# A change to a kernel

A Trainium2 kernel in raw Bass. Each change is traced through the code before it is run; then its result is given, and at the end why.

## The inputs

From the reference program:

~~~python
kernel_name = 'mk_cond_resid_d2_seqx_r8_7426c0'
~~~

The reference program's inputs, by name, type and shape:

~~~text
x: float32 [64, 32, 512]
itok_B_0_7: int32 [64]
itok_B_4_50: int32 [64]
L0_cond_W: float32 [512, 512]
L0_cond_Wr: float32 [8, 512]
L0_cond_A: float32 [8, 16, 512]
L0_cond_B: float32 [8, 512, 16]
L1_cond_A: float32 [64, 512, 16]
L1_cond_B: float32 [64, 16, 512]
~~~

## The kernel

This version passes the check below.

~~~python
from contextlib import ExitStack
import concourse.bass as bass
from concourse import mybir
P = 128
F32 = mybir.dt.float32
F32R = mybir.dt.float32r
BF16 = mybir.dt.bfloat16
I32 = mybir.dt.int32
U32 = mybir.dt.uint32
ALU = mybir.AluOpType
ACT = mybir.ActivationFunctionType
LANG_BIAS = 5.0
SCALING0 = 32.0 / 16.0
WARM = 6
def two_block_kernel(nc, x, adapter_id, adapter_list, language_id, w, aw, b0, a1, b1, out, *, tokens_per_batch,
                     experts, rank, adapters):
    _, NB, K, TB = x.shape
    D = K * P
    AWN = aw.shape[2]
    H = experts * rank
    TILES = TB // P
    BPG = P // rank
    GT = BPG * tokens_per_batch
    GPB = TB // GT
    NG = NB * GPB
    CW = 32
    CT = P // CW
    BPT = CW // rank
    NT = BPT * tokens_per_batch
    assert H == P and GPB == 2 and K == 4 and TILES == 4 and TILES // 2 * AWN <= 512
    SLOTS = 2 * GPB
    with ExitStack() as ctx:
        def sb(name, shape, dt=F32):
            return ctx.enter_context(nc.sbuf_tensor(name, shape, dt))
        def psum(name):
            return ctx.enter_context(nc.psum_tensor(name, [P, 512], F32))
        def sem(name):
            return ctx.enter_context(nc.semaphore(name))
        xs = sb("xs", [P, NB, K, TB])
        x_hi, x_lo = sb("x_hi", [P, 2, K, TB], F32R), sb("x_lo", [P, 2, K, TB], F32R)
        ws = sb("ws", [P, K, K, P])
        w_hi, w_lo = sb("w_hi", [P, K, K, P], F32R), sb("w_lo", [P, K, K, P], F32R)
        aws = sb("aws", [P, K, AWN])
        b0s = sb("b0s", [P, D])
        b0_hi, b0_lo = sb("b0_hi", [P, D], F32R), sb("b0_lo", [P, D], F32R)
        rows = sb("rows", [P, SLOTS, D])
        b1s = sb("b1s", [P, NG, BPG * rank, K])
        a1_ops = sb("a1_ops", [P, SLOTS, 2, D], F32R)
        a1_hi, a1_rest = sb("a1_hi", [P, GPB, D], F32R), sb("a1_rest", [P, GPB, D])
        logits = sb("logits", [P, TILES, experts])
        top = sb("top", [P, TILES, 8])
        top_at = sb("top_at", [P, TILES, 8], U32)
        gap = sb("gap", [P, TILES])
        gap_exp = sb("gap_exp", [P, TILES])
        denom = sb("denom", [P, TILES])
        inv = sb("inv", [P, TILES])
        weight = sb("weight", [P, TILES, 2])
        picked = sb("picked", [P, TILES, 2, experts])
        picked_w = sb("picked_w", [P, TILES, 2, experts])
        gate = sb("gate", [P, TILES, experts])
        gated = sb("gated", [P, TILES, H])
        gt_hi, gt_lo = sb("gt_hi", [P, TB], F32R), sb("gt_lo", [P, TB], F32R)
        down = sb("down", [P, GPB, GT])
        down_ops = sb("down_ops", [P, SLOTS, 2, GT], F32R)
        zeros = sb("zeros", [P, 512], BF16)
        table_warm = sb("table_warm", [P, 1])
        ident = sb("ident", [P, P])
        own_batch = sb("own_batch", [P, BPG])
        own_in_half = sb("own_in_half", [P, BPG // 2])
        expert_no = sb("expert_no", [P, experts])
        part_no = sb("part_no", [P, 1], I32)
        rank_no = sb("rank_no", [P, 1], I32)
        adapter_ids = sb("adapter_ids", [P, NG], I32)
        adapter_row = sb("adapter_row", [1, NG * BPG], I32)
        row_wrap = sb("row_wrap", [1, NG * BPG], I32)
        row_wrapped = sb("row_wrapped", [1, NG * BPG], I32)
        row_clamped = sb("row_clamped", [1, NG * BPG], I32)
        wrap = sb("wrap", [P, NG], I32)
        wrapped = sb("wrapped", [P, NG], I32)
        clamped = sb("clamped", [P, NG], I32)
        row_at = sb("row_at", [P, NG], I32)
        language_ids = sb("language_ids", [P, NB, TILES], I32)
        is_language = sb("is_language", [P, NB, TILES, experts])
        bias = sb("bias", [P, NB, TILES, experts])
        main = [psum(f"main{i}") for i in range(4)]
        aw_ps = [psum(f"aw_ps{i}") for i in range(2)]
        side = [psum(f"side{i}") for i in range(2)]
        adapter_loaded, language_loaded = sem("adapter_loaded"), sem("language_loaded")
        x0_loaded = [sem(f"x0_loaded{c}") for c in range(K)]
        x_loaded = [None] + [sem(f"x_loaded{t}") for t in range(1, NB)]
        w_loaded = [sem(f"w_loaded{c}") for c in range(K)]
        aw_loaded = [sem("aw_loaded0"), sem("aw_loaded_rest")]
        b0_loaded = sem("b0_loaded")
        rows_loaded = [sem(f"rows_loaded{g}") for g in range(NG)]
        b1_loaded = [sem(f"b1_loaded{g}") for g in range(NG)]
        stored = sem("stored")
        const_step, const_ready = sem("const_step"), sem("const_ready")
        x_lo_ready, a1_lo_ready, w_lo_ready = sem("x_lo_ready"), sem("a1_lo_ready"), sem("w_lo_ready")
        w_hi_ready, b0_hi_ready = sem("w_hi_ready"), sem("b0_hi_ready")
        x_hi_ready, a1_hi_ready, a1_packed = sem("x_hi_ready"), sem("a1_hi_ready"), sem("a1_packed")
        gt_hi_ready, down_hi_ready = sem("gt_hi_ready"), sem("down_hi_ready")
        exp_ready = sem("exp_ready")
        zeros_ready, w0_hi_ready, w0_lo_ready = sem("zeros_ready"), sem("w0_hi_ready"), sem("w0_lo_ready")
        b0_lo_ready = sem("b0_lo_ready")
        x0_lo_ready, x1_ready = sem("x0_lo_ready"), sem("x1_ready")
        gt_lo_ready = sem("gt_lo_ready")
        down_ready, down_lo_ready = sem("down_ready"), sem("down_lo_ready")
        pads_ready = sem("pads_ready")
        gap_ready, gated_ready = sem("gap_ready"), sem("gated_ready")
        x2_ready, row_at_ready, row_clamped_ready = sem("x2_ready"), sem("row_at_ready"), sem("row_clamped_ready")
        vector_step = sem("vector_step")
        aw_done, base_done, lora_done = sem("aw_done"), sem("base_done"), sem("lora_done")
        gt_done, down_done, up_done = sem("gt_done"), sem("down_done"), sem("up_done")
        PARTS = K * GPB
        up_banks = main[2:] + side[:1] + aw_ps + side[:1] + aw_ps
        EARLY = 5
        last_banks = main + side + aw_ps
        last_x1_banks = [main[K - 1], aw_ps[0]]
        halves = [slice(0, P // 2), slice(P // 2, P)]
        def packed(g):
            return g // GPB < NB - 1
        def h_parts(u):
            if u == 0:
                banks, n = [side[1], side[0]] + aw_ps, 1
            else:
                banks, n = aw_ps, TILES // 2
            return [(slice(i * n, (i + 1) * n), bank[:, 0:n * AWN].rearrange("p (j n) -> p j n", j=n))
                    for i, bank in enumerate(banks)]
        block = ctx.enter_context(nc.Block())
        @block.sync
        def _(sp):
            for c in range(K):
                sp.dma_start(xs[:, 0, c, :], x[:, 0, c, :]).then_inc(x0_loaded[c], 16)
            sp.dma_start(ws[:, 0], w[:, 0]).then_inc(w_loaded[0], 16)
            sp.dma_start(ws[:, 1], w[:, 1]).then_inc(w_loaded[1], 16)
            sp.dma_start(adapter_ids[:], adapter_id).then_inc(adapter_loaded, 16)
            sp.dma_start(adapter_row[:], adapter_list).then_inc(adapter_loaded, 16)
            sp.dma_start(language_ids[:], language_id.rearrange("p (t j) -> p t j", t=NB)).then_inc(language_loaded, 16)
            sp.dma_start(ws[:, 2], w[:, 2]).then_inc(w_loaded[2], 16)
            sp.dma_start(b0s[:], b0).then_inc(b0_loaded, 16)
            sp.dma_start(ws[:, 3], w[:, 3]).then_inc(w_loaded[3], 16)
            sp.dma_start(xs[:, 1], x[:, 1]).then_inc(x_loaded[1], 16)
            def load_b1(g):
                _, ids = nc.values_load_multi_w_load_instructions(
                    row_clamped[0:1, g * BPG:(g + 1) * BPG], engines=[mybir.EngineType.SP], min_val=0,
                    max_val=adapters - 1, skip_runtime_bounds_check_because="VectorE clamped them")
                for b, adapter in enumerate(ids):
                    sp.dma_start(b1s[:, g, b * rank:(b + 1) * rank],
                                 b1[bass.ds(adapter, 1)].rearrange("a p (r k) -> p (a r) k", k=K))\
                      .then_inc(b1_loaded[g], 16)
            sp.wait_ge(row_clamped_ready, 1)
            for t in range(NB):
                for g in range(t * GPB, (t + 1) * GPB):
                    load_b1(g)
                if t + 2 < NB:
                    sp.dma_start(xs[:, t + 2], x[:, t + 2]).then_inc(x_loaded[t + 2], 16)
            for t in range(NB - 1):
                for c in range(K):
                    sp.wait_ge(x2_ready, t * PARTS + (c + 1) * GPB)
                    sp.dma_start(out[:, t, c, :], xs[:, t, c, :]).then_inc(stored, 16)
            for s in range(GPB):
                n = slice(s * GT, (s + 1) * GT)
                for c in range(2, K + 1, 2):
                    sp.wait_ge(x2_ready, (NB - 1) * PARTS + s * K + c)
                    sp.dma_start(out[:, NB - 1, c - 2:c, n], xs[:, NB - 1, c - 2:c, n]).then_inc(stored, 16)
            sp.wait_ge(stored, 16 * (K * (NB - 1) + GPB * K // 2))
        @block.gpsimd
        def _(pool):
            nc.gpsimd.iota(part_no[:], [[0, 1]], base=0, channel_multiplier=1).then_inc(const_ready, 1)
            nc.gpsimd.iota(expert_no[:], [[1, experts]], base=0, channel_multiplier=0,
                           allow_small_or_imprecise_dtypes=True).then_inc(const_ready, 1)
            nc.gpsimd.memset(ident[:], 0.0).then_inc(const_step, 1)
            nc.gpsimd.memset(own_batch[:], 1.0).then_inc(const_step, 1)
            pool.wait_ge(const_step, 2)
            nc.gpsimd.affine_select(out=ident[:], in_=ident[:], compare_op=ALU.not_equal, fill=1.0, base=0,
                                    pattern=[[-1, P]], channel_multiplier=1).then_inc(const_ready, 1)
            nc.gpsimd.affine_select(out=own_batch[:], in_=own_batch[:], compare_op=ALU.is_ge, fill=0.0, base=0,
                                    pattern=[[-rank, BPG]], channel_multiplier=1).then_inc(const_step, 1)
            pool.wait_ge(const_step, 3)
            nc.gpsimd.affine_select(out=own_batch[:], in_=own_batch[:], compare_op=ALU.is_ge, fill=0.0,
                                    base=rank - 1, pattern=[[rank, BPG]],
                                    channel_multiplier=-1).then_inc(const_ready, 1)
            def gather(g):
                if g >= SLOTS:
                    pool.wait_ge(a1_hi_ready, g - SLOTS + 1)
                    pool.wait_ge(a1_lo_ready, g - SLOTS + 1)
                nc.gpsimd.indirect_dma_start(
                    rows[:, g % SLOTS], None, a1,
                    bass.IndirectOffsetOnAxis(ap=row_at[:, g:g + 1], axis=0)).then_inc(rows_loaded[g], 16)
            def split_a1(g):
                pool.wait_ge(a1_hi_ready, g + 1)
                if g >= SLOTS:
                    pool.wait_ge(up_done, PARTS * (g // GPB - 1))
                s = g % SLOTS
                if packed(g):
                    if g >= GPB:
                        pool.wait_ge(a1_packed, g - GPB + 1)
                    hi, lo = a1_hi[:, g % GPB], a1_rest[:, g % GPB]
                else:
                    hi, lo = a1_ops[:, s, 0], a1_ops[:, s, 1]
                nc.gpsimd.tensor_tensor(lo, rows[:, s], hi.bitcast(F32), ALU.subtract).then_inc(a1_lo_ready, 1)
            for c in range(1, K):
                pool.wait_ge(w_hi_ready, c)
                nc.gpsimd.tensor_tensor(w_lo[:, c], ws[:, c], w_hi[:, c].bitcast(F32),
                                        ALU.subtract).then_inc(w_lo_ready, 1)
            pool.wait_ge(row_at_ready, 1)
            for g in range(GPB):
                gather(g)
            for t in range(1, NB + 1):
                if t < NB:
                    for c in range(K):
                        pool.wait_ge(x_hi_ready, t * K + c + 1)
                        if t >= 2 and c == 0:
                            pool.wait_ge(base_done, (t - 1) * K)
                        nc.gpsimd.tensor_tensor(x_lo[:, t % 2, c], xs[:, t, c], x_hi[:, t % 2, c].bitcast(F32),
                                                ALU.subtract).then_inc(x_lo_ready, 1)
                if t == 1:
                    for g in range(GPB, SLOTS):
                        gather(g)
                for g in range((t - 1) * GPB, t * GPB):
                    split_a1(g)
                    if g >= 1 and g - 1 + SLOTS < NG:
                        gather(g - 1 + SLOTS)
        @block.scalar
        def _(act):
            act.dma_start(aws[:, 0], aw[:, 0]).then_inc(aw_loaded[0], 16)
            act.dma_start(aws[:, 1:], aw[:, 1:]).then_inc(aw_loaded[1], 16)
            act.wait_ge(zeros_ready, 1)
            nc.scalar.activation(table_warm[:], zeros[:, 0:1], ACT.Exp)
            def round_hi(dst, src, ready):
                nc.scalar.activation(dst, src, ACT.Copy).then_inc(ready, 1)
            def w_half(c):
                act.wait_ge(w_loaded[c], 16)
                round_hi(w_hi[:, c], ws[:, c], w_hi_ready)
            def x_half(t, c):
                if t == 0:
                    act.wait_ge(x0_loaded[c], 16)
                elif c == 0:
                    act.wait_ge(x_loaded[t], 16)
                    if t >= 2:
                        act.wait_ge(base_done, (t - 1) * K)
                round_hi(x_hi[:, t % 2, c], xs[:, t, c], x_hi_ready)
            def a1_half(g):
                act.wait_ge(rows_loaded[g], 16)
                if g >= SLOTS:
                    act.wait_ge(up_done, PARTS * (g // GPB - 1))
                s = g % SLOTS
                if packed(g):
                    if g >= GPB:
                        act.wait_ge(a1_lo_ready, g - GPB + 1)
                    round_hi(a1_hi[:, g % GPB], rows[:, s], a1_hi_ready)
                else:
                    round_hi(a1_ops[:, s, 0], rows[:, s], a1_hi_ready)
            def pack_a1(g):
                act.wait_ge(a1_lo_ready, g + 1)
                s = g % SLOTS
                for h, own in enumerate(halves):
                    nc.scalar.activation(a1_ops[own, s, h], a1_hi[own, g % GPB], ACT.Copy)
                    last = nc.scalar.activation(a1_ops[halves[1 - h], s, h], a1_rest[own, g % GPB], ACT.Copy)
                last.then_inc(a1_packed, 1)
            def exp_gap(u):
                act.wait_ge(gap_ready, u + 1)
                nc.scalar.activation(gap_exp[:], gap[:], ACT.Exp).then_inc(exp_ready, 1)
            def gt_half(u):
                act.wait_ge(gt_done, u + 1)
                if u >= 1:
                    act.wait_ge(lora_done, u * K)
                round_hi(gt_hi[:], side[1][:], gt_hi_ready)
            def down_half(g):
                act.wait_ge(down_ready, g + 1)
                if g >= SLOTS:
                    act.wait_ge(up_done, PARTS * (g // GPB - 1))
                s = g % SLOTS
                if packed(g):
                    for to in (0, 1):
                        for h, own in enumerate(halves):
                            last = nc.scalar.activation(down_ops[halves[h ^ to], s, h, 0:GT // 2],
                                                        down[own, g % GPB, 0:GT // 2], ACT.Copy)
                        last.then_inc(down_hi_ready, 1)
                else:
                    round_hi(down_ops[:, s, 0], down[:, g % GPB], down_hi_ready)
            for c in range(K):
                x_half(0, c)
            for c in range(1, K):
                w_half(c)
            act.wait_ge(b0_loaded, 16)
            round_hi(b0_hi[:], b0s[:], b0_hi_ready)
            exp_gap(0)
            for c in range(K):
                x_half(1, c)
            gt_half(0)
            for t in range(NB - 1):
                if t == 0:
                    for g in range(GPB):
                        a1_half(g)
                    for g in range(GPB):
                        pack_a1(g)
                exp_gap(t + 1)
                for g in range(t * GPB, (t + 1) * GPB):
                    down_half(g)
                gt_half(t + 1)
                for g in range((t + 1) * GPB, (t + 2) * GPB):
                    a1_half(g)
                if t + 2 < NB:
                    for c in range(K):
                        x_half(t + 2, c)
                    for g in range((t + 1) * GPB, (t + 2) * GPB):
                        pack_a1(g)
            for g in range((NB - 1) * GPB, NG):
                down_half(g)
        @block.vector
        def _(dve):
            steps = [0]
            def then_wait(instruction):
                steps[0] += 1
                instruction.then_inc(vector_step, 1)
                dve.wait_ge(vector_step, steps[0])
            def split_lo(dst, src, hi, ready):
                nc.vector.tensor_tensor(dst, src, hi.bitcast(F32), ALU.subtract).then_inc(ready, 1)
            def top_two(u):
                dve.wait_ge(aw_done, u + 1)
                for j, h in h_parts(u):
                    last = nc.vector.tensor_tensor(logits[:, j], h[:, :, H:AWN], bias[:, u, j], ALU.add)
                then_wait(last)
                for j in range(TILES):
                    last = nc.vector.max(top[:, j], logits[:, j])
                then_wait(last)
                nc.vector.tensor_tensor(gap[:], top[:, :, 1], top[:, :, 0], ALU.subtract).then_inc(gap_ready, 1)
            def pick():
                for j in range(TILES):
                    last = nc.vector.max_index(top_at[:, j], top[:, j], logits[:, j])
                then_wait(last)
                then_wait(nc.vector.tensor_tensor(
                    picked[:], top_at[:, :, 0:2].unsqueeze(3).broadcast_to([P, TILES, 2, experts]),
                    expert_no[:].unsqueeze(1).unsqueeze(1).broadcast_to([P, TILES, 2, experts]), ALU.is_equal))
            def gate_h(u):
                dve.wait_ge(exp_ready, u + 1)
                then_wait(nc.vector.tensor_scalar(denom[:], gap_exp[:], 1.0, None, ALU.add))
                then_wait(nc.vector.reciprocal(inv[:], denom[:]))
                nc.vector.tensor_scalar(weight[:, :, 0], inv[:], SCALING0, None, ALU.mult)
                then_wait(nc.vector.scalar_tensor_tensor(weight[:, :, 1], gap_exp[:], SCALING0, inv[:],
                                                         ALU.mult, ALU.mult))
                then_wait(nc.vector.tensor_tensor(
                    picked_w[:], picked[:], weight[:].unsqueeze(3).broadcast_to([P, TILES, 2, experts]), ALU.mult))
                then_wait(nc.vector.tensor_tensor(gate[:], picked_w[:, :, 0], picked_w[:, :, 1], ALU.add))
                if u >= 1:
                    dve.wait_ge(gt_done, u)
                for j, h in h_parts(u):
                    last = nc.vector.tensor_tensor(
                        gated[:, j].rearrange("p j (e r) -> p j e r", e=experts),
                        h[:, :, 0:H].rearrange("p j (e r) -> p j e r", e=experts),
                        gate[:, j].unsqueeze(3).broadcast_to([P, j.stop - j.start, experts, rank]), ALU.mult)
                    if j.stop in (TILES // 2, TILES):
                        last.then_inc(gated_ready, 1)
            def add_x1(t, c):
                dve.wait_ge(lora_done, t * K + c + 1)
                nc.vector.tensor_tensor(xs[:, t, c], main[c][:], xs[:, t, c], ALU.add).then_inc(x1_ready, 1)
            def add_x1_last(s):
                n = slice(s * GT, (s + 1) * GT)
                dve.wait_ge(lora_done, NB * K + s)
                nc.vector.tensor_tensor(xs[:, NB - 1, K - 1, n], last_x1_banks[s][:, 0:GT], xs[:, NB - 1, K - 1, n],
                                        ALU.add).then_inc(x1_ready, 1)
            def mask_down(g):
                dve.wait_ge(down_done, g + 1)
                tiles, own = (CT // 2, own_in_half) if packed(g) else (CT, own_batch)
                spread = [P, tiles, BPT, tokens_per_batch]
                nc.vector.tensor_tensor(
                    down[:, g % GPB, 0:tiles * NT].rearrange("p (j b n) -> p j b n", j=tiles, b=BPT),
                    side[g % 2][:, 0:NT].rearrange("p (b n) -> p b n", b=BPT).unsqueeze(1).broadcast_to(spread),
                    own[:].rearrange("p (j b) -> p j b", j=tiles).unsqueeze(3).broadcast_to(spread),
                    ALU.mult).then_inc(down_ready, 1)
            def down_rest(g):
                s = g % SLOTS
                if packed(g):
                    dve.wait_ge(down_hi_ready, 2 * g + 1)
                    for h, own in enumerate(halves):
                        last = nc.vector.tensor_tensor(
                            down_ops[own, s, h, GT // 2:], down[own, g % GPB, 0:GT // 2],
                            down_ops[own, s, h, 0:GT // 2].bitcast(F32), ALU.subtract)
                    last.then_inc(down_lo_ready, 1)
                else:
                    dve.wait_ge(down_hi_ready, NG - GPB + g + 1)
                    split_lo(down_ops[:, s, 1], down[:, g % GPB], down_ops[:, s, 0], down_lo_ready)
            def gt_rest(u):
                dve.wait_ge(gt_hi_ready, u + 1)
                split_lo(gt_lo[:], side[1][:], gt_hi[:], gt_lo_ready)
            def add_x2_last(s, c):
                n = slice(s * GT, (s + 1) * GT)
                dve.wait_ge(up_done, (NB - 1) * PARTS + s * K + c + 1)
                nc.vector.tensor_tensor(xs[:, NB - 1, c, n], last_banks[s * K + c][:, 0:GT], xs[:, NB - 1, c, n],
                                        ALU.add).then_inc(x2_ready, 1)
            def add_x2(t, parts):
                def one(i, part):
                    c, s = divmod(i, GPB)
                    to = xs[:, t, c, s * GT:(s + 1) * GT].rearrange("p (h n) -> p h n", h=2)
                    return nc.vector.tensor_tensor(
                        to, up_banks[i][:].rearrange("p (h q n) -> p h q n", h=2, q=2)[:, :, part], to, ALU.add)
                for i in parts:
                    dve.wait_ge(up_done, t * PARTS + i + 1)
                    last = one(i, 0)
                then_wait(last)
                for i in parts:
                    one(i, 1).then_inc(x2_ready, 1)
            nc.vector.memset(zeros[:], 0.0).then_inc(zeros_ready, 1)
            for c in range(K):
                dve.wait_ge(x_hi_ready, c + 1)
                split_lo(x_lo[:, 0, c], xs[:, 0, c], x_hi[:, 0, c], x0_lo_ready)
            dve.wait_ge(w_loaded[0], 16)
            nc.vector.tensor_copy(w_hi[:, 0], ws[:, 0]).then_inc(w0_hi_ready, 1)
            dve.wait_ge(w0_hi_ready, 1)
            split_lo(w_lo[:, 0], ws[:, 0], w_hi[:, 0], w0_lo_ready)
            dve.wait_ge(const_ready, 2)
            dve.wait_ge(adapter_loaded, 32)
            then_wait(nc.vector.tensor_scalar(rank_no[:], part_no[:], rank - 1, None, ALU.bitwise_and))
            then_wait(nc.vector.tensor_scalar(wrap[:], adapter_ids[:], 0.0, float(adapters), ALU.is_lt, ALU.mult))
            then_wait(nc.vector.tensor_tensor(wrapped[:], wrap[:], adapter_ids[:], ALU.add))
            then_wait(nc.vector.tensor_scalar(clamped[:], wrapped[:], 0.0, float(adapters - 1), ALU.max, ALU.min))
            nc.vector.scalar_tensor_tensor(row_at[:], clamped[:], float(rank), rank_no[:].broadcast_to([P, NG]),
                                           ALU.mult, ALU.add).then_inc(row_at_ready, 1)
            then_wait(nc.vector.tensor_scalar(row_wrap[:], adapter_row[:], 0.0, float(adapters), ALU.is_lt, ALU.mult))
            then_wait(nc.vector.tensor_tensor(row_wrapped[:], row_wrap[:], adapter_row[:], ALU.add))
            nc.vector.tensor_scalar(row_clamped[:], row_wrapped[:], 0.0, float(adapters - 1), ALU.max,
                                    ALU.min).then_inc(row_clamped_ready, 1)
            dve.wait_ge(language_loaded, 16)
            then_wait(nc.vector.tensor_tensor(
                is_language[:].rearrange("p t j e -> p (t j) e"),
                language_ids[:].rearrange("p t j -> p (t j)").unsqueeze(2).broadcast_to([P, NB * TILES, experts]),
                expert_no[:].unsqueeze(1).broadcast_to([P, NB * TILES, experts]), ALU.is_equal))
            then_wait(nc.vector.tensor_scalar(bias[:], is_language[:], LANG_BIAS, None, ALU.mult))
            for h in range(2):
                nc.vector.memset(down_ops[halves[1 - h], :, h, GT // 2:].bitcast(F32), 0.0).then_inc(pads_ready, 1)
            dve.wait_ge(b0_hi_ready, 1)
            split_lo(b0_lo[:], b0s[:], b0_hi[:], b0_lo_ready)
            top_two(0)
            pick()
            gate_h(0)
            gt_rest(0)
            dve.wait_ge(const_ready, 4)
            then_wait(nc.vector.tensor_tensor(own_in_half[:], own_batch[:, 0:BPG // 2], own_batch[:, BPG // 2:],
                                              ALU.add))
            for t in range(NB):
                more = t + 1 < NB
                for c in range(K):
                    if c == 2 and t >= 1:
                        add_x2(t - 1, range(EARLY, PARTS))
                    if c == (K - 1 if t else 1) and more:
                        top_two(t + 1)
                    if more or c < K - 1:
                        add_x1(t, c)
                if more:
                    pick()
                    for g in range(t * GPB, (t + 1) * GPB):
                        mask_down(g)
                    gate_h(t + 1)
                    for g in range(t * GPB, (t + 1) * GPB):
                        down_rest(g)
                    gt_rest(t + 1)
                    for i in range(0, EARLY, 2):
                        add_x2(t, range(i, min(i + 2, EARLY)))
            add_x1_last(0)
            mask_down(NG - 2)
            add_x1_last(1)
            down_rest(NG - 2)
            mask_down(NG - 1)
            for i in range(GPB * K):
                if i == 2:
                    down_rest(NG - 1)
                add_x2_last(*divmod(i, K))
        @block.tensor
        def _(pe):
            def base(t, c):
                if c == 0:
                    pe.wait_ge(w0_hi_ready, 1)
                else:
                    pe.wait_ge(w_hi_ready, c)
                if t >= 1:
                    if c < 2:
                        pe.wait_ge(x1_ready, (t - 1) * K + c + 1)
                    else:
                        pe.wait_ge(x2_ready, (t - 1) * PARTS + c - 1)
                base_products(t, c, main[c][:], slice(0, TB))
            def base_products(t, c, out_ap, n):
                s = t % 2
                for k in range(K):
                    if c == 0:
                        pe.wait_ge(x_hi_ready, t * K + k + 1)
                    nc.tensor.matmul(out_ap, w_hi[:, c, k], x_hi[:, s, k, n], start=(k == 0), stop=False)
                if c == 0:
                    pe.wait_ge(w0_lo_ready, 1)
                else:
                    pe.wait_ge(w_lo_ready, c)
                for k in range(K):
                    nc.tensor.matmul(out_ap, w_lo[:, c, k], x_hi[:, s, k, n], start=False, stop=False)
                for k in range(K):
                    if t == 0 and c == 0:
                        pe.wait_ge(x0_lo_ready, k + 1)
                    elif c == 0:
                        pe.wait_ge(x_lo_ready, (t - 1) * K + k + 1)
                    last = nc.tensor.matmul(out_ap, w_hi[:, c, k], x_lo[:, s, k, n], start=False, stop=False)
                last.then_inc(base_done, 1)
            def lora(t, c):
                if c == 0:
                    pe.wait_ge(gt_hi_ready, t + 1)
                    pe.wait_ge(b0_hi_ready, 1)
                    pe.wait_ge(b0_lo_ready, 1)
                    pe.wait_ge(gt_lo_ready, t + 1)
                lora_products(c, main[c][:], slice(0, TB))
            def lora_products(c, out_ap, n):
                m = slice(c * P, (c + 1) * P)
                nc.tensor.matmul(out_ap, b0_hi[:, m], gt_hi[:, n], start=False, stop=False)
                nc.tensor.matmul(out_ap, b0_lo[:, m], gt_hi[:, n], start=False, stop=False)
                nc.tensor.matmul(out_ap, b0_hi[:, m], gt_lo[:, n], start=False, stop=True).then_inc(lora_done, 1)
            def base_last(s):
                pe.wait_ge(x2_ready, (NB - 2) * PARTS + (K - 2 if s == 0 else PARTS - 1))
                base_products(NB - 1, K - 1, last_x1_banks[s][:, 0:GT], slice(s * GT, (s + 1) * GT))
            def lora_last(s):
                lora_products(K - 1, last_x1_banks[s][:, 0:GT], slice(s * GT, (s + 1) * GT))
            def aw_product(u, j, k):
                h = [h[:, j - js.start] for js, h in h_parts(u) if js.start <= j < js.stop][0]
                return nc.tensor.matmul(h, xs[:, u, k, j * P:(j + 1) * P], aws[:, k], start=(k == 0), stop=(k == K - 1))
            def aw_first():
                for k in range(K):
                    if k <= 1:
                        pe.wait_ge(aw_loaded[k], 16)
                    pe.wait_ge(x0_loaded[k], 16)
                    for j in range(TILES):
                        last = aw_product(0, j, k)
                last.then_inc(aw_done, 1)
            def aw_tiles(u):
                pe.wait_ge(x_loaded[u], 16)
                pe.wait_ge(gated_ready, u * 2)
                if u >= 2:
                    pe.wait_ge(x2_ready, (u - 1) * PARTS)
                for j in range(TILES):
                    for k in range(K):
                        last = aw_product(u, j, k)
                last.then_inc(aw_done, 1)
            def gt_transposes(u):
                pe.wait_ge(gated_ready, u * 2 + 1)
                if u == 0:
                    pe.wait_ge(const_ready, 3)
                else:
                    pe.wait_ge(down_ready, u * GPB)
                for j in range(TILES):
                    if j == TILES // 2:
                        pe.wait_ge(gated_ready, u * 2 + 2)
                    last = nc.tensor.transpose(side[1][:, j * P:(j + 1) * P], gated[:, j], ident[:])
                last.then_inc(gt_done, 1)
            def down_part(g, k):
                t, s = g // GPB, g % GPB
                if t == NB - 1 and k == K - 1:
                    pe.wait_ge(x1_ready, NB * K + s)
                else:
                    pe.wait_ge(x1_ready, t * K + k + 1)
                if k == 0:
                    pe.wait_ge(b1_loaded[g], 16 * BPG)
                    if s == 1:
                        pe.wait_ge(gt_lo_ready, t + 1)
                    elif t >= 1:
                        pe.wait_ge(x2_ready, t * PARTS)
                for j in range(CT):
                    n = s * GT + j * NT
                    last = nc.tensor.matmul(side[s][j * CW:(j + 1) * CW, 0:NT], b1s[:, g, j * CW:(j + 1) * CW, k],
                                            xs[:, t, k, n:n + NT], start=(k == 0), stop=(k == K - 1),
                                            tile_position=(0, j * CW))
                if k == K - 1:
                    last.then_inc(down_done, 1)
            def up(t, i):
                bank = up_banks[i]
                c, s = divmod(i, GPB)
                g, a = t * GPB + s, (t * GPB + s) % SLOTS
                if i < GPB:
                    pe.wait_ge(a1_packed, g + 1)
                    pe.wait_ge(down_hi_ready, 2 * g + 2)
                    pe.wait_ge(down_lo_ready, g + 1)
                    pe.wait_ge(pads_ready, 2)
                if bank in main:
                    pe.wait_ge(x1_ready, t * K + main.index(bank) + 1)
                if i >= EARLY:
                    pe.wait_ge(x2_ready, t * PARTS + up_banks.index(bank) + 1)
                for h in range(2):
                    last = nc.tensor.matmul(bank[:, h * GT:(h + 1) * GT], a1_ops[:, a, h, c * P:(c + 1) * P],
                                            down_ops[:, a, h], start=True, stop=True)
                last.then_inc(up_done, 1)
            def up_last(s, c):
                g, a, m = NG - GPB + s, (NG - GPB + s) % SLOTS, slice(c * P, (c + 1) * P)
                bank = last_banks[s * K + c]
                if c == 0:
                    pe.wait_ge(a1_lo_ready, g + 1)
                    pe.wait_ge(down_hi_ready, NG - GPB + g + 1)
                nc.tensor.matmul(bank[:, 0:GT], a1_ops[:, a, 0, m], down_ops[:, a, 0], start=True, stop=False)
                nc.tensor.matmul(bank[:, 0:GT], a1_ops[:, a, 1, m], down_ops[:, a, 0], start=False, stop=False)
                if c == 0:
                    pe.wait_ge(down_lo_ready, g + 1)
                nc.tensor.matmul(bank[:, 0:GT], a1_ops[:, a, 0, m], down_ops[:, a, 1], start=False, stop=True)\
                  .then_inc(up_done, 1)
            pe.wait_ge(zeros_ready, 1)
            for _ in range(WARM):
                nc.tensor.matmul(main[0][:], zeros[:, 0:P], zeros[:], start=True, stop=True)
            aw_first()
            base(0, 0)
            base(0, 1)
            base(0, 2)
            gt_transposes(0)
            base(0, 3)
            for c in range(K):
                if c == 1:
                    aw_tiles(1)
                lora(0, c)
            for t in range(NB - 1):
                for k in range(K - 1):
                    down_part(t * GPB, k)
                    down_part(t * GPB + 1, k)
                down_part(t * GPB, K - 1)
                down_part(t * GPB + 1, K - 1)
                base(t + 1, 0)
                gt_transposes(t + 1)
                base(t + 1, 1)
                for i in range(EARLY):
                    up(t, i)
                lora(t + 1, 0)
                lora(t + 1, 1)
                base(t + 1, 2)
                for i in range(EARLY, PARTS):
                    up(t, i)
                lora(t + 1, 2)
                if t + 2 < NB:
                    base(t + 1, 3)
                    aw_tiles(t + 2)
                    lora(t + 1, 3)
            base_last(0)
            lora_last(0)
            for k in range(K - 1):
                down_part(NG - 2, k)
            base_last(1)
            down_part(NG - 2, K - 1)
            lora_last(1)
            for k in range(K):
                down_part(NG - 1, k)
            for i in range(GPB * K):
                up_last(*divmod(i, K))
def kernel(x, itok_B_0_7, itok_B_4_50, L0_cond_W, L0_cond_Wr, L0_cond_A, L0_cond_B, L1_cond_A, L1_cond_B):
    import numpy as np
    import concourse.bacc as bacc
    from concourse.bass_utils import run_bass_kernel_spmd
    x, w, wr, a0, b0, a1, b1 = (np.asarray(v) for v in (
        x, L0_cond_W, L0_cond_Wr, L0_cond_A, L0_cond_B, L1_cond_A, L1_cond_B))
    adapter, language = np.asarray(itok_B_4_50), np.asarray(itok_B_0_7)
    B, T, D = x.shape
    E, R, _ = a0.shape
    NA = a1.shape[0]
    K, TB = D // P, 512
    NB = B * T // TB
    arrays = {
        "x_t": x.reshape(NB, TB, K, P).transpose(3, 0, 2, 1),
        "adapter_id": np.repeat(adapter.reshape(-1, P // R).T, R, axis=0),
        "adapter_list": adapter.reshape(1, B),
        "language_id": np.repeat(language.reshape(-1, P // T).T, T, axis=0),
        "w_t": w.reshape(K, P, K, P).transpose(3, 0, 2, 1),
        "aw_t": np.concatenate([a0.reshape(E * R, D), wr]).T.reshape(K, P, -1).transpose(1, 0, 2),
        "b0_t": b0.transpose(0, 2, 1).reshape(E * R, D),
        "a1_t": a1.transpose(0, 2, 1).reshape(NA * R, D),
        "b1_t": b1.reshape(NA, R, K, P).transpose(0, 3, 1, 2).reshape(NA, P, R * K),
    }
    arrays = {k: np.ascontiguousarray(v) for k, v in arrays.items()}
    nc = bacc.Bacc("TRN2", target_bir_lowering=False, num_devices=1)
    aps = [nc.dram_tensor(k, v.shape, mybir.dt.from_np(v.dtype), kind="ExternalInput").ap() for k, v in arrays.items()]
    out = nc.dram_tensor("out_t", arrays["x_t"].shape, F32, kind="ExternalOutput").ap()
    two_block_kernel(nc, *aps, out, tokens_per_batch=T, experts=E, rank=R, adapters=NA)
    r = run_bass_kernel_spmd(nc, [arrays], core_ids=[0])
    return r.results[0]["out_t"].transpose(1, 3, 2, 0).reshape(B, T, D)
~~~

## The check

Each version is built for the chip and then run in the instruction-level simulator with its race detector on. The run must end, and the outputs must be finite and agree with the reference within bounds. A version can fail by a data race, a semaphore race, a deadlock, NaN or inf, wrong values, a read of memory that it has not written, or a refusal by the build. The simulator fills memory that was never written with NaN and refuses most reads of bytes that still belong to an earlier tile.

## Change 1, to the kernel above

~~~diff
--- before.py
+++ after.py
@@ -12,7 +12,7 @@
 LANG_BIAS = 5.0
 SCALING0 = 32.0 / 16.0
 WARM = 6
-def two_block_kernel(nc, x, adapter_id, adapter_list, language_id, w, aw, b0, a1, b1, out, *, tokens_per_batch,
+def two_block_kernel(nc, x, adapter, language_id, w, aw, b0, a1, b1, out, *, tokens_per_batch,
                      experts, rank, adapters):
     _, NB, K, TB = x.shape
     D = K * P
@@ -70,18 +70,15 @@
         expert_no = sb("expert_no", [P, experts])
         part_no = sb("part_no", [P, 1], I32)
         rank_no = sb("rank_no", [P, 1], I32)
-        adapter_ids = sb("adapter_ids", [P, NG], I32)
-        adapter_row = sb("adapter_row", [1, NG * BPG], I32)
-        row_wrap = sb("row_wrap", [1, NG * BPG], I32)
-        row_wrapped = sb("row_wrapped", [1, NG * BPG], I32)
-        row_clamped = sb("row_clamped", [1, NG * BPG], I32)
-        wrap = sb("wrap", [P, NG], I32)
-        wrapped = sb("wrapped", [P, NG], I32)
-        clamped = sb("clamped", [P, NG], I32)
+        IDS = NG + NG * BPG
+        adapter_ids = sb("adapter_ids", [P, IDS], I32)
+        wrap = sb("wrap", [P, IDS], I32)
+        wrapped = sb("wrapped", [P, IDS], I32)
+        clamped = sb("clamped", [P, IDS], I32)
+        row_base = sb("row_base", [P, NG], I32)
         row_at = sb("row_at", [P, NG], I32)
         language_ids = sb("language_ids", [P, NB, TILES], I32)
         is_language = sb("is_language", [P, NB, TILES, experts])
-        bias = sb("bias", [P, NB, TILES, experts])
         main = [psum(f"main{i}") for i in range(4)]
         aw_ps = [psum(f"aw_ps{i}") for i in range(2)]
         side = [psum(f"side{i}") for i in range(2)]
@@ -107,8 +104,8 @@
         down_ready, down_lo_ready = sem("down_ready"), sem("down_lo_ready")
         pads_ready = sem("pads_ready")
         gap_ready, gated_ready = sem("gap_ready"), sem("gated_ready")
-        x2_ready, row_at_ready, row_clamped_ready = sem("x2_ready"), sem("row_at_ready"), sem("row_clamped_ready")
-        vector_step = sem("vector_step")
+        x2_ready, row_at_ready, clamped_ready = sem("x2_ready"), sem("row_at_ready"), sem("clamped_ready")
+        vector_step, index_step = sem("vector_step"), sem("index_step")
         aw_done, base_done, lora_done = sem("aw_done"), sem("base_done"), sem("lora_done")
         gt_done, down_done, up_done = sem("gt_done"), sem("down_done"), sem("up_done")
         PARTS = K * GPB
@@ -132,23 +129,22 @@
             for c in range(K):
                 sp.dma_start(xs[:, 0, c, :], x[:, 0, c, :]).then_inc(x0_loaded[c], 16)
             sp.dma_start(ws[:, 0], w[:, 0]).then_inc(w_loaded[0], 16)
+            sp.dma_start(language_ids[:], language_id.rearrange("p (t j) -> p t j", t=NB)).then_inc(language_loaded, 16)
+            sp.dma_start(adapter_ids[:], adapter).then_inc(adapter_loaded, 16)
             sp.dma_start(ws[:, 1], w[:, 1]).then_inc(w_loaded[1], 16)
-            sp.dma_start(adapter_ids[:], adapter_id).then_inc(adapter_loaded, 16)
-            sp.dma_start(adapter_row[:], adapter_list).then_inc(adapter_loaded, 16)
-            sp.dma_start(language_ids[:], language_id.rearrange("p (t j) -> p t j", t=NB)).then_inc(language_loaded, 16)
             sp.dma_start(ws[:, 2], w[:, 2]).then_inc(w_loaded[2], 16)
             sp.dma_start(b0s[:], b0).then_inc(b0_loaded, 16)
             sp.dma_start(ws[:, 3], w[:, 3]).then_inc(w_loaded[3], 16)
             sp.dma_start(xs[:, 1], x[:, 1]).then_inc(x_loaded[1], 16)
             def load_b1(g):
                 _, ids = nc.values_load_multi_w_load_instructions(
-                    row_clamped[0:1, g * BPG:(g + 1) * BPG], engines=[mybir.EngineType.SP], min_val=0,
-                    max_val=adapters - 1, skip_runtime_bounds_check_because="VectorE clamped them")
+                    clamped[0:1, NG + g * BPG:NG + (g + 1) * BPG], engines=[mybir.EngineType.SP], min_val=0,
+                    max_val=adapters - 1, skip_runtime_bounds_check_because="GpSimd clamped them")
                 for b, adapter in enumerate(ids):
                     sp.dma_start(b1s[:, g, b * rank:(b + 1) * rank],
                                  b1[bass.ds(adapter, 1)].rearrange("a p (r k) -> p (a r) k", k=K))\
                       .then_inc(b1_loaded[g], 16)
-            sp.wait_ge(row_clamped_ready, 1)
+            sp.wait_ge(clamped_ready, 1)
             for t in range(NB):
                 for g in range(t * GPB, (t + 1) * GPB):
                     load_b1(g)
@@ -166,17 +162,17 @@
             sp.wait_ge(stored, 16 * (K * (NB - 1) + GPB * K // 2))
         @block.gpsimd
         def _(pool):
-            nc.gpsimd.iota(part_no[:], [[0, 1]], base=0, channel_multiplier=1).then_inc(const_ready, 1)
+            nc.gpsimd.iota(part_no[:], [[0, 1]], base=0, channel_multiplier=1).then_inc(const_step, 1)
             nc.gpsimd.iota(expert_no[:], [[1, experts]], base=0, channel_multiplier=0,
                            allow_small_or_imprecise_dtypes=True).then_inc(const_ready, 1)
             nc.gpsimd.memset(ident[:], 0.0).then_inc(const_step, 1)
             nc.gpsimd.memset(own_batch[:], 1.0).then_inc(const_step, 1)
-            pool.wait_ge(const_step, 2)
+            pool.wait_ge(const_step, 3)
             nc.gpsimd.affine_select(out=ident[:], in_=ident[:], compare_op=ALU.not_equal, fill=1.0, base=0,
                                     pattern=[[-1, P]], channel_multiplier=1).then_inc(const_ready, 1)
             nc.gpsimd.affine_select(out=own_batch[:], in_=own_batch[:], compare_op=ALU.is_ge, fill=0.0, base=0,
                                     pattern=[[-rank, BPG]], channel_multiplier=1).then_inc(const_step, 1)
-            pool.wait_ge(const_step, 3)
+            pool.wait_ge(const_step, 4)
             nc.gpsimd.affine_select(out=own_batch[:], in_=own_batch[:], compare_op=ALU.is_ge, fill=0.0,
                                     base=rank - 1, pattern=[[rank, BPG]],
                                     channel_multiplier=-1).then_inc(const_ready, 1)
@@ -199,10 +195,20 @@
                 else:
                     hi, lo = a1_ops[:, s, 0], a1_ops[:, s, 1]
                 nc.gpsimd.tensor_tensor(lo, rows[:, s], hi.bitcast(F32), ALU.subtract).then_inc(a1_lo_ready, 1)
-            for c in range(1, K):
-                pool.wait_ge(w_hi_ready, c)
-                nc.gpsimd.tensor_tensor(w_lo[:, c], ws[:, c], w_hi[:, c].bitcast(F32),
-                                        ALU.subtract).then_inc(w_lo_ready, 1)
+            nc.gpsimd.tensor_scalar(rank_no[:], part_no[:], rank - 1, None, ALU.bitwise_and).then_inc(index_step, 1)
+            pool.wait_ge(adapter_loaded, 16)
+            nc.gpsimd.tensor_scalar(wrap[:], adapter_ids[:], 0.0, float(adapters), ALU.is_lt,
+                                    ALU.mult).then_inc(index_step, 1)
+            pool.wait_ge(index_step, 2)
+            nc.gpsimd.tensor_tensor(wrapped[:], wrap[:], adapter_ids[:], ALU.add).then_inc(index_step, 1)
+            pool.wait_ge(index_step, 3)
+            nc.gpsimd.tensor_scalar(clamped[:], wrapped[:], 0.0, float(adapters - 1), ALU.max,
+                                    ALU.min).then_inc(clamped_ready, 1)
+            pool.wait_ge(clamped_ready, 1)
+            nc.gpsimd.tensor_scalar(row_base[:], clamped[:, 0:NG], float(rank), None, ALU.mult).then_inc(index_step, 1)
+            pool.wait_ge(index_step, 4)
+            nc.gpsimd.tensor_tensor(row_at[:], row_base[:], rank_no[:].broadcast_to([P, NG]),
+                                    ALU.add).then_inc(row_at_ready, 1)
             pool.wait_ge(row_at_ready, 1)
             for g in range(GPB):
                 gather(g)
@@ -283,9 +289,9 @@
                 x_half(0, c)
             for c in range(1, K):
                 w_half(c)
+            exp_gap(0)
             act.wait_ge(b0_loaded, 16)
             round_hi(b0_hi[:], b0s[:], b0_hi_ready)
-            exp_gap(0)
             for c in range(K):
                 x_half(1, c)
             gt_half(0)
@@ -320,7 +326,8 @@
             def top_two(u):
                 dve.wait_ge(aw_done, u + 1)
                 for j, h in h_parts(u):
-                    last = nc.vector.tensor_tensor(logits[:, j], h[:, :, H:AWN], bias[:, u, j], ALU.add)
+                    last = nc.vector.scalar_tensor_tensor(logits[:, j], is_language[:, u, j], LANG_BIAS,
+                                                          h[:, :, H:AWN], ALU.mult, ALU.add)
                 then_wait(last)
                 for j in range(TILES):
                     last = nc.vector.max(top[:, j], logits[:, j])
@@ -401,7 +408,16 @@
                 then_wait(last)
                 for i in parts:
                     one(i, 1).then_inc(x2_ready, 1)
+            def w_rest(c):
+                dve.wait_ge(w_hi_ready, c)
+                split_lo(w_lo[:, c], ws[:, c], w_hi[:, c], w_lo_ready)
             nc.vector.memset(zeros[:], 0.0).then_inc(zeros_ready, 1)
+            for h in range(2):
+                nc.vector.memset(down_ops[halves[1 - h], :, h, GT // 2:].bitcast(F32), 0.0).then_inc(pads_ready, 1)
+            dve.wait_ge(const_ready, 3)
+            nc.vector.tensor_tensor(own_in_half[:], own_batch[:, 0:BPG // 2], own_batch[:, BPG // 2:],
+                                    ALU.add).then_inc(vector_step, 1)
+            steps[0] += 1
             for c in range(K):
                 dve.wait_ge(x_hi_ready, c + 1)
                 split_lo(x_lo[:, 0, c], xs[:, 0, c], x_hi[:, 0, c], x0_lo_ready)
@@ -409,35 +425,20 @@
             nc.vector.tensor_copy(w_hi[:, 0], ws[:, 0]).then_inc(w0_hi_ready, 1)
             dve.wait_ge(w0_hi_ready, 1)
             split_lo(w_lo[:, 0], ws[:, 0], w_hi[:, 0], w0_lo_ready)
-            dve.wait_ge(const_ready, 2)
-            dve.wait_ge(adapter_loaded, 32)
-            then_wait(nc.vector.tensor_scalar(rank_no[:], part_no[:], rank - 1, None, ALU.bitwise_and))
-            then_wait(nc.vector.tensor_scalar(wrap[:], adapter_ids[:], 0.0, float(adapters), ALU.is_lt, ALU.mult))
-            then_wait(nc.vector.tensor_tensor(wrapped[:], wrap[:], adapter_ids[:], ALU.add))
-            then_wait(nc.vector.tensor_scalar(clamped[:], wrapped[:], 0.0, float(adapters - 1), ALU.max, ALU.min))
-            nc.vector.scalar_tensor_tensor(row_at[:], clamped[:], float(rank), rank_no[:].broadcast_to([P, NG]),
-                                           ALU.mult, ALU.add).then_inc(row_at_ready, 1)
-            then_wait(nc.vector.tensor_scalar(row_wrap[:], adapter_row[:], 0.0, float(adapters), ALU.is_lt, ALU.mult))
-            then_wait(nc.vector.tensor_tensor(row_wrapped[:], row_wrap[:], adapter_row[:], ALU.add))
-            nc.vector.tensor_scalar(row_clamped[:], row_wrapped[:], 0.0, float(adapters - 1), ALU.max,
-                                    ALU.min).then_inc(row_clamped_ready, 1)
             dve.wait_ge(language_loaded, 16)
             then_wait(nc.vector.tensor_tensor(
                 is_language[:].rearrange("p t j e -> p (t j) e"),
                 language_ids[:].rearrange("p t j -> p (t j)").unsqueeze(2).broadcast_to([P, NB * TILES, experts]),
                 expert_no[:].unsqueeze(1).broadcast_to([P, NB * TILES, experts]), ALU.is_equal))
-            then_wait(nc.vector.tensor_scalar(bias[:], is_language[:], LANG_BIAS, None, ALU.mult))
-            for h in range(2):
-                nc.vector.memset(down_ops[halves[1 - h], :, h, GT // 2:].bitcast(F32), 0.0).then_inc(pads_ready, 1)
+            w_rest(1)
+            top_two(0)
+            pick()
+            w_rest(2)
+            gate_h(0)
+            w_rest(3)
             dve.wait_ge(b0_hi_ready, 1)
             split_lo(b0_lo[:], b0s[:], b0_hi[:], b0_lo_ready)
-            top_two(0)
-            pick()
-            gate_h(0)
             gt_rest(0)
-            dve.wait_ge(const_ready, 4)
-            then_wait(nc.vector.tensor_tensor(own_in_half[:], own_batch[:, 0:BPG // 2], own_batch[:, BPG // 2:],
-                                              ALU.add))
             for t in range(NB):
                 more = t + 1 < NB
                 for c in range(K):
@@ -538,7 +539,7 @@
             def gt_transposes(u):
                 pe.wait_ge(gated_ready, u * 2 + 1)
                 if u == 0:
-                    pe.wait_ge(const_ready, 3)
+                    pe.wait_ge(const_ready, 2)
                 else:
                     pe.wait_ge(down_ready, u * GPB)
                 for j in range(TILES):
@@ -653,8 +654,8 @@
     NB = B * T // TB
     arrays = {
         "x_t": x.reshape(NB, TB, K, P).transpose(3, 0, 2, 1),
-        "adapter_id": np.repeat(adapter.reshape(-1, P // R).T, R, axis=0),
-        "adapter_list": adapter.reshape(1, B),
+        "adapter": np.concatenate([np.repeat(adapter.reshape(-1, P // R).T, R, axis=0),
+                                   np.broadcast_to(adapter.reshape(1, B), (P, B))], axis=1),
         "language_id": np.repeat(language.reshape(-1, P // T).T, T, axis=0),
         "w_t": w.reshape(K, P, K, P).transpose(3, 0, 2, 1),
         "aw_t": np.concatenate([a0.reshape(E * R, D), wr]).T.reshape(K, P, -1).transpose(1, 0, 2),
~~~

### Trace

1. Hunks in order.
- Signature: `adapter_id, adapter_list` become `adapter`.
- Buffers: the `row_*` chain and `bias` go. `adapter_ids`, `wrap`, `wrapped` and `clamped` widen to `[P, IDS]`, and `row_base` is new.
- Semaphores: `row_clamped_ready` becomes `clamped_ready`, and `index_step` is new.
- Sync: one adapter load, moved with the language load before `ws[:, 1]`. `load_b1` reads `clamped[0:1, NG+...]`.
- GpSimd: `part_no` increments `const_step`, with waits now 3 and 4. The `w_lo` loop is replaced by index arithmetic.
- Scalar: `exp_gap(0)` moves before `b0_hi`.
- Vector: `top_two` fuses the bias. Pad memsets and `own_in_half` move to the front. `w_rest` is new, and the index arithmetic and `const_ready` 4 wait go.
- Tensor: `gt_transposes(0)` waits for `const_ready` 2.
- Host: adapter arrays are concatenated.

2. Does argument order still match? `*aps` follows dict order: x_t, adapter, language_id, w_t, aw_t, b0_t, a1_t, b1_t. The signature has the same order. The loop variable `adapter` is local to `load_b1`, so `sp.dma_start(adapter_ids[:], adapter)` still reads the parameter.

3. Shapes. The repeated part is [P, NG] and the broadcast part is [P, B], with B = NG*BPG, so the width equals `IDS`. Row 0 of columns NG + g*BPG onward holds the batch list in order, as `adapter_list` did. The columns are all written by one DMA, and `wrap`, `wrapped` and `clamped` cover the full width. `row_base` takes columns 0:NG. The old row buffers reserved their bytes on all partitions as well, so moving them into the wide tensors barely changes space.

4. `const_step` and `const_ready`. Increments of `const_step` before the first wait: `part_no`, `ident`, `own_batch`, exactly 3, so wait 3 requires all of them. The first own_batch select makes 4, and wait 4 follows. `const_ready`: `expert_no` 1, ident select 2, final own_batch select 3. Can the third arrive before the ident select and satisfy the tensor wait of 2? It waits for `const_step` 4, which needs the own_batch select queued behind the ident select. Each Q7 core takes its share in queue order, and completion needs all eight, so ident is complete first. Value 2 therefore means expert_no and ident.

5. The vector wait `const_ready` 3 covers expert_no, ident and own_batch. It stands before `own_in_half` and the `is_language` comparison. The GpSimd constants depend on no other engine, so no cycle starts here.

6. `own_in_half` increments `vector_step` to 1 with `steps[0] += 1` and no wait. The next `then_wait` is `is_language`, target 2, which needs both increments. Its reader, `mask_down(0)`, comes far later, past that wait. Counts from there stay exact.

7. Index chain on GpSimd. `rank_no` reads `part_no`, behind `const_step` 4. It raises `index_step` to 1, `wrap` to 2; wait 2; `wrapped` to 3; wait 3; `clamped` raises `clamped_ready` to 1; wait 1; `row_base` to 4; wait 4; `row_at`. Each wait equals the full count issued, so no increment can stand in for another. `rank_no` is included in waits 2 and 4. `adapter_loaded` receives 16 from one DMA, and 16 is awaited before `adapter_ids` is read. The gather waits for `row_at_ready` 1. Sync waits for `clamped_ready` 1 before its register loads.

8. Values: is_lt 0 times adapters, plus the id, then max 0 and min adapters-1, as before. The product with rank, formerly fused, is a separate integer store of a small whole number. All are exact below 2^24. Elementwise instructions touch their own partitions only.

9. Are the operands legal on GpSimd? All are in SBUF, and no instruction touches PSUM. `rank_no` uses `ALU.bitwise_and` on int32 in a GpSimd `tensor_scalar`. The Trainium skill does not say whether that engine takes a 32-bit bitwise operation. It is the one instruction form with no twin on GpSimd in the passing version, and it remains a build risk that the printed lines do not settle.

10. Fused bias: `scalar_tensor_tensor(logits, is_language, 5.0, h, mult, add)` gives is_language*5 + h. The PSUM rule in the Trainium skill permits one PSUM tensor input on VectorE; only `h` is in PSUM. Shapes are [P, n, experts], n = 1 for u = 0 and 2 later. `is_language` is complete by step 6.

11. `w_rest(c)`: waits `w_hi_ready` c, raised in order by `w_half(1..3)` on ScalarE, each after `w_loaded[c]`. So both `ws` and `w_hi` are complete. `w_lo_ready` reaches 1, 2, 3 in order, and `base(0, c)` waits for c. GpSimd no longer increments it.

12. Cycle check at start:
- Scalar: x halves, w halves, exp_gap(0), b0_hi, x_half(1), gt_half(0).
- Vector: x_lo, w0, language, w_rest(1), top_two(0), pick, w_rest(2), gate_h(0), w_rest(3), b0_lo, gt_rest(0).
- Tensor: aw_first, base 0, 1, 2, gt_transposes(0), base 3, then lora.

`top_two(0)` needs `aw_done` 1, which only loads gate. exp_gap(0) needs `gap_ready` 1, given by top_two(0) after w_rest(1), whose `w_hi` precedes exp_gap on ScalarE. gate_h(0) needs `exp_ready` 1. base(0,2) needs `w_lo_ready` 2, issued before gate_h(0). Transposes need gated 1 and 2; gt_half(0) then gt_rest(0). b0_hi comes before gt_half(0). Every edge points forward.

13. Does GpSimd lose an ordering with its removed `w_hi_ready` waits? Its next x_lo(1, c) waits for `x_hi_ready` K+c+1, which implies `x_loaded[1]`, and slot 1 of `x_lo` is fresh. For t = 2 it waits for `base_done` K, and slot 0, formerly written by VectorE, was read by those bases after `x0_lo_ready`. Ordered.

14. The early pad memsets raise `pads_ready` to 2 before any write of `down_ops`. ScalarE's packed writes cover only `0:GT // 2`, and `down_rest` covers own halves, so pads survive. The unpacked slots reuse them after long chains: down_half(g) needs `down_ready`, which VectorE produces later. Nothing reads removed names `bias`, `row_clamped` or `row_wrap`.

15. Weighing: counts, shapes and the startup cycle all close. The riskiest new access is GpSimd reading `row_base` and `rank_no` for `row_at`, closed by `pool.wait_ge(index_step, 4)`. The open item is the int32 bitwise_and on GpSimd, which would surface at the build. A pass is the expected result.

Verdict before the run: it passes the check (chance of passing: 73 in 100).

### Result

The version was refused by the build.

~~~text
AssertionError: tensor_scalar on nc.gpsimd: op0=bitwise_and and op1=bypass must each be one of bypass, add, subtract, mult, max, min, is_equal, is_gt, is_ge, is_le, is_lt, the Pool engine's TENSOR_SCALAR op set (neuron-cc: NCC_IXCG966 "Instruction engine check failed (Pool)"; a bit-vector op pair is a Vector-engine-only form there, NCC_IBIR766). not_equal and the bit-vector ops run on nc.vector.tensor_scalar; divide, pow, mod and abs_max on neither engine's tensor_scalar
  line 670, in kernel: two_block_kernel(nc, *aps, out, tokens_per_batch=T, experts=E, rank=R, adapters=NA)
  line 163, in two_block_kernel: @block.gpsimd
  line 198, in _: nc.gpsimd.tensor_scalar(rank_no[:], part_no[:], rank - 1, None, ALU.bitwise_and).then_inc(index_step, 1)
~~~

## Trying a fix

Step 9 found it: `rank_no` uses `ALU.bitwise_and`, outside the Pool set the message lists; the other new GpSimd `tensor_scalar` operations are inside. VectorE must compute it after `const_ready` 3, which implies `part_no`, and signal GpSimd before `row_at`. `index_step` then counts one less.

~~~diff
--- before.py
+++ after.py
@@ -106,5 +106,5 @@
         gap_ready, gated_ready = sem("gap_ready"), sem("gated_ready")
         x2_ready, row_at_ready, clamped_ready = sem("x2_ready"), sem("row_at_ready"), sem("clamped_ready")
-        vector_step, index_step = sem("vector_step"), sem("index_step")
+        vector_step, index_step, rank_no_ready = sem("vector_step"), sem("index_step"), sem("rank_no_ready")
         aw_done, base_done, lora_done = sem("aw_done"), sem("base_done"), sem("lora_done")
         gt_done, down_done, up_done = sem("gt_done"), sem("down_done"), sem("up_done")
@@ -196,16 +196,16 @@
                     hi, lo = a1_ops[:, s, 0], a1_ops[:, s, 1]
                 nc.gpsimd.tensor_tensor(lo, rows[:, s], hi.bitcast(F32), ALU.subtract).then_inc(a1_lo_ready, 1)
-            nc.gpsimd.tensor_scalar(rank_no[:], part_no[:], rank - 1, None, ALU.bitwise_and).then_inc(index_step, 1)
             pool.wait_ge(adapter_loaded, 16)
             nc.gpsimd.tensor_scalar(wrap[:], adapter_ids[:], 0.0, float(adapters), ALU.is_lt,
                                     ALU.mult).then_inc(index_step, 1)
+            pool.wait_ge(index_step, 1)
+            nc.gpsimd.tensor_tensor(wrapped[:], wrap[:], adapter_ids[:], ALU.add).then_inc(index_step, 1)
             pool.wait_ge(index_step, 2)
-            nc.gpsimd.tensor_tensor(wrapped[:], wrap[:], adapter_ids[:], ALU.add).then_inc(index_step, 1)
-            pool.wait_ge(index_step, 3)
             nc.gpsimd.tensor_scalar(clamped[:], wrapped[:], 0.0, float(adapters - 1), ALU.max,
                                     ALU.min).then_inc(clamped_ready, 1)
             pool.wait_ge(clamped_ready, 1)
             nc.gpsimd.tensor_scalar(row_base[:], clamped[:, 0:NG], float(rank), None, ALU.mult).then_inc(index_step, 1)
-            pool.wait_ge(index_step, 4)
+            pool.wait_ge(index_step, 3)
+            pool.wait_ge(rank_no_ready, 1)
             nc.gpsimd.tensor_tensor(row_at[:], row_base[:], rank_no[:].broadcast_to([P, NG]),
                                     ALU.add).then_inc(row_at_ready, 1)
@@ -416,4 +416,5 @@
                 nc.vector.memset(down_ops[halves[1 - h], :, h, GT // 2:].bitcast(F32), 0.0).then_inc(pads_ready, 1)
             dve.wait_ge(const_ready, 3)
+            nc.vector.tensor_scalar(rank_no[:], part_no[:], rank - 1, None, ALU.bitwise_and).then_inc(rank_no_ready, 1)
             nc.vector.tensor_tensor(own_in_half[:], own_batch[:, 0:BPG // 2], own_batch[:, BPG // 2:],
                                     ALU.add).then_inc(vector_step, 1)
~~~

The operation returns to the engine that ran it in the passing version. `const_ready` 3 follows `const_step` 4, so `part_no` is complete. VectorE waits only for GpSimd constants queued earlier, so no cycle forms. `index_step` now reaches 1, 2 and 3 from `wrap`, `wrapped` and `row_base`, matching its waits. The added semaphore is a small count risk; a later build refusal or a fault hidden by this one weighs more, but a pass is likely. Chance of passing: 86 in 100.

The patched version passed the check.

The run confirms that the builder accepts the mask on VectorE and that the race detector finds the new handoff ordered; the patched version was not run on a chip. The patch cures the fault. It gives up one part of the change: `rank_no` leaves GpSimd, so `row_at` again depends on VectorE. The `const_ready` 3 wait was already there. The renumbered `index_step` waits were not tested apart from the move.

## Why change 1 failed

The deciding rule comes from the message: the build holds both operations of a GpSimd `tensor_scalar` to the Pool engine's own set and leaves bit-vector operations to VectorE. Before the change the mask was issued on `nc.vector`, and that protected it. The assertion is raised while the GpSimd block is being built, before any run.

On a chip. The build refuses this version, so no program exists and nothing reaches a chip.

The trace in hindsight. Step 9 reached the right line and asked the right question about `ALU.bitwise_and`, then left it as a "build risk that the printed lines do not settle", and step 15 forecast a pass over it. The trace gave no ground for expecting GpSimd to take the operation; its use on VectorE before the change shows only that VectorE takes it.

Step 9 is also false where it calls this "the one instruction form with no twin on GpSimd". The kernel before the change has no GpSimd `tensor_scalar` at all: that block holds iota, memset, `affine_select`, `tensor_tensor` subtract and the indirect DMA. So `wrap`, `clamped` and `row_base` were new forms too, and each of their operations needed the same question. The printed code showed the move from `nc.vector` to `nc.gpsimd`, and that bitwise_and was the only bit-vector operation among them; the list itself came with the message.

Step 15 then named the `row_at` read as the riskiest access, though its waits were counted correctly and the unclosed operation ranked above it. Step 12 is loose where it says that only loads gate `aw_done` 1: TensorE also passes `pe.wait_ge(zeros_ready, 1)` before `aw_first()`. VectorE raises `zeros_ready` with its first instruction, so the cycle check still closes.

To carry over. When a `tensor_scalar` moves from VectorE to GpSimd, check its op0 and op1 against GpSimd's own `tensor_scalar` set, which leaves out the bit-vector operations and also `not_equal`. A legality question left open on such a move should outweigh waits that have been counted and closed.
